# A change to a kernel

A Trainium2 kernel in Tile for eight cores. Each change is traced through the code before it is run; then its result is given, and at the end why.

## The inputs

From the reference program:

~~~python
kernel_name = 'mk_adaln_d1_jaxref_r8_888ff4'
~~~

The reference program's inputs, by name, type and shape, before any split over the cores:

~~~text
L0_attn_x: bfloat16 [1, 2048, 256]
L0_attn_rms_w: bfloat16 [256]
L0_attn_wq: bfloat16 [256, 256]
L0_attn_wk: bfloat16 [256, 64]
L0_attn_wv: bfloat16 [256, 64]
L0_attn_wo: bfloat16 [256, 256]
L0_ffn_gate_weight: bfloat16 [16, 256]
L0_ffn_e_score_correction_bias: bfloat16 [16]
L0_ffn_gate_w: bfloat16 [16, 128, 256]
L0_ffn_up_w: bfloat16 [16, 128, 256]
L0_ffn_down_w: bfloat16 [16, 256, 128]
L0_ffn_sh_gate_w: bfloat16 [256, 256]
L0_ffn_sh_up_w: bfloat16 [256, 256]
L0_ffn_sh_down_w: bfloat16 [256, 256]
L0_c: bfloat16 [1, 256]
L0_wmod: bfloat16 [256, 1536]
~~~

## The kernel

This version passes the check below.

~~~python
import ml_dtypes
import numpy as np
import concourse.bass as bass
from concourse import mybir
A = mybir.AluOpType
F = mybir.ActivationFunctionType
X = mybir.AxisListType.X
BF = mybir.dt.bfloat16
F32 = mybir.dt.float32
HF = mybir.dt.float16
AX8 = ("core_a", "core_b", "hbm")
NEG = -1e30
def input_shard_spec():
    return {
        "L0_ffn_gate_w": (AX8, None, None),
        "L0_ffn_up_w": (AX8, None, None),
        "L0_ffn_down_w": (AX8, None, None),
        "L0_ffn_sh_gate_w": (AX8, None),
        "L0_ffn_sh_up_w": (AX8, None),
        "L0_ffn_sh_down_w": (AX8, None),
    }
def _tables():
    d = np.arange(16)
    inv = 1.0 / 10000.0 ** (np.arange(0, 16, 2) / 16.0)
    sgn = np.where(d % 2 == 0, -1.0, 1.0)
    rope = np.zeros((8, 128, 896), np.float32)
    mask = np.zeros((8, 128, 288 + 512), np.float32)
    i = np.arange(32)[:, None]
    for c in range(8):
        pos = 256 * c - 64 + np.arange(320)
        ang = np.maximum(pos, 0)[None, :] * inv[d // 2][:, None]
        cos, sin = np.cos(ang), np.sin(ang) * sgn[:, None]
        q = np.concatenate([0.25 * cos[:, 64:], -0.25 * sin[:, 64:]], 0)
        rope[c, :, 0:256] = np.tile(q, (4, 1))
        rope[c, :, 256:576] = np.tile(cos, (8, 1))
        rope[c, :, 576:896] = np.tile(np.concatenate([sin, -sin], 0), (4, 1))
        jj = np.arange(96)[None, :]
        for v in range(3):
            ok = (jj >= i) & (jj <= i + 64)
            if c == 0 and v < 2:
                ok = ok & (jj >= 64 - 32 * v)
            mask[c, :, 96 * v : 96 * v + 96] = np.tile(np.where(ok, 0.0, NEG), (4, 1))
        j = np.arange(128)[None, :]
        for v in range(2):
            for t in range(2):
                qi = 32 * t + i
                ok = (j >= qi) & (j <= qi + 64)
                if c == 0 and v == 0:
                    ok = ok & (j >= 64)
                o = 288 + (v * 2 + t) * 128
                mask[c, :, o : o + 128] = np.tile(np.where(ok, 0.0, NEG), (4, 1))
    ident = np.eye(128, dtype=np.float32)
    onehot = np.tile(np.eye(32, dtype=np.float32), (4, 4))
    const = np.concatenate([ident, onehot], 1)
    b = ml_dtypes.bfloat16
    return rope.astype(np.float16), mask.astype(b), const.astype(b)
def kernel(tc, ins, outs):
    nc = tc.nc
    S, V, G, T, SP = nc.scalar, nc.vector, nc.gpsimd, nc.tensor, nc.sync
    x_d = ins["L0_attn_x"][0]
    out = outs[0]
    rope_np, mask_np, const_np = _tables()
    rope_d = nc.inline_tensor(rope_np, name="rope_t")
    mask_d = nc.inline_tensor(mask_np, name="mask_t")
    const_d = nc.inline_tensor(const_np, name="const_t")
    with (
        tc.sbuf_pool(name="sb", bufs=1) as sb,
        tc.sbuf_pool(name="wk", bufs=3) as wk,
        tc.psum_pool(name="ps", bufs=8) as ps,
        tc.tile_pool(name="dr", bufs=1, space=bass.MemoryType.DRAM) as dr,
    ):
        def bank(name, dt=F32):
            return ps.tile([128, 512 if dt == F32 else 1024], dt, name=name, tag="bk")
        def sbt(shape, dt, name):
            return sb.tile(shape, dt, name=name)
        warm = sbt([128, 512], BF, "warm")
        G.memset(warm[:], 0.0)
        epsln = sbt([128, 2], F32, "epsln")
        G.memset(epsln[:, 0:1], 1e-5)
        G.memset(epsln[:, 1:2], 1e-6)
        onesm = sbt([128, 128], BF, "onesm")
        G.memset(onesm[:], 1.0 / 256.0)
        xh = sbt([128, 256], BF, "xh")
        G.memset(xh[64:128, :], 0.0)
        gs8 = sbt([128, 2, 8], F32, "gs8")
        G.memset(gs8[:], NEG)
        vaug = sbt([128, 4, 4, 17], HF, "vaug")
        G.memset(vaug[:], 1.0)
        S.preload_act_table_set("natural_log_exp_and_others")
        pid = SP.partition_id()
        xt = sbt([128, 2, 256], BF, "xt")
        const = sbt([128, 256], BF, "const")
        crt = sbt([128, 2], BF, "crt")
        rmt = sbt([128, 2], BF, "rmt")
        gwn = sbt([32, 128], BF, "gwn")
        wmod = sbt([128, 2, 1536], BF, "wmod")
        wm_d = ins["L0_wmod"].rearrange("(c p) n -> p c n", p=128)
        natg = sbt([128, 2, 256], BF, "natg")
        natu = sbt([128, 2, 256], BF, "natu")
        natd = sbt([128, 2, 2, 128], BF, "natd")
        nats = sbt([96, 256], BF, "nats")
        wq = sbt([128, 2, 256], BF, "wq")
        wkb = sbt([128, 2, 64], BF, "wkb")
        wvb = sbt([128, 2, 64], BF, "wvb")
        wo = sbt([128, 2, 256], BF, "wo")
        rope = sbt([128, 896], HF, "rope")
        mask = sbt([128, 800], BF, "mask")
        biasb = sbt([128, 16], BF, "biasb")
        S.dma_start(out=wmod[:, :, 0:512], in_=wm_d[:, :, 0:512])
        S.dma_start(out=crt[:], in_=ins["L0_c"].rearrange("o (c p) -> p (o c)", p=128))
        S.dma_start(out=const[:], in_=const_d[:])
        SP.dma_start(out=xt[:], in_=x_d[bass.ds(pid * 256, 256), :].rearrange("(t p) f -> p t f", p=128))
        SP.dma_start(out=xh[0:64, :], in_=x_d[bass.ds(((pid + 7) % 8) * 256 + 192, 64), :])
        SP.dma_start(out=rmt[:], in_=ins["L0_attn_rms_w"].rearrange("(c p) -> p c", p=128))
        SP.dma_start(out=wkb[:], in_=ins["L0_attn_wk"].rearrange("(c p) n -> p c n", p=128))
        SP.dma_start(out=wq[:], in_=ins["L0_attn_wq"].rearrange("(c p) n -> p c n", p=128))
        SP.dma_start(out=rope[:], in_=rope_d[bass.ds(pid, 1)].rearrange("o p w -> (o p) w"))
        SP.dma_start(out=wvb[:], in_=ins["L0_attn_wv"].rearrange("(c p) n -> p c n", p=128))
        SP.dma_start(out=natg[:], in_=ins["L0_ffn_gate_w"].rearrange("n f h -> f n h"))
        SP.dma_start(out=natu[:], in_=ins["L0_ffn_up_w"].rearrange("n f h -> f n h"))
        SP.dma_start(out=wmod[:, :, 512:1536], in_=wm_d[:, :, 512:1536])
        SP.dma_start(out=mask[:], in_=mask_d[bass.ds(pid, 1)].rearrange("o p w -> (o p) w"))
        SP.dma_start(out=nats[0:32, :], in_=ins["L0_ffn_sh_gate_w"][:])
        SP.dma_start(out=nats[32:64, :], in_=ins["L0_ffn_sh_up_w"][:])
        SP.dma_start(out=nats[64:96, :], in_=ins["L0_ffn_sh_down_w"][:])
        SP.dma_start(out=natd[:], in_=ins["L0_ffn_down_w"].rearrange("n (c p) f -> p n c f", p=128))
        SP.dma_start(out=wo[:], in_=ins["L0_attn_wo"].rearrange("(c p) n -> p c n", p=128))
        SP.dma_start(out=gwn[:], in_=ins["L0_ffn_gate_weight"].rearrange("n (c p) -> (n c) p", p=128))
        SP.dma_start(
            out=biasb[:], in_=ins["L0_ffn_e_score_correction_bias"][:].partition_broadcast(128)
        )
        ident = const[:, 0:128]
        idh = sbt([128, 128], HF, "idh")
        G.tensor_copy(out=idh[:], in_=ident)
        onehot = const[:, 128:256]
        wpkA = sbt([128, 1216], BF, "wpkA")
        wpkB = sbt([128, 512], BF, "wpkB")
        wallA = sbt([128, 8, 1216], BF, "wallA")
        wallB = sbt([128, 8, 512], BF, "wallB")
        fin = [sbt([128, 256], BF, f"fin{t}") for t in range(2)]
        every = [sbt([128, 8, 256], BF, f"every{t}") for t in range(2)]
        with tc.collective(
            replica_groups=[list(range(8))],
            shared_outs=[wallA[:], wallB[:], every[0][:], every[1][:]],
            sems=4,
        ) as cc, tc.manual_schedule(
            engines={mybir.EngineType.PE, mybir.EngineType.Activation, mybir.EngineType.DVE}
        ):
            wps = bank("wps")
            def spin(k, n=256):
                for _ in range(k):
                    T.matmul(wps[:, 0:n], lhsT=warm[:, 0:128], rhs=warm[:, 0:n], start=True, stop=True)
            spin(11)
            ec = sbt([128, 2], F32, "ec")
            cs = sbt([128, 2], HF, "cs")
            S.activation(out=ec[:], in_=crt[:], func=F.Exp, scale=-1.0)
            S.activation(out=ec[:], in_=ec[:], func=F.Ln, bias=1.0)
            S.activation(out=ec[:], in_=ec[:], func=F.Exp, scale=-1.0)
            for c in range(2):
                S.mul(cs[:, c : c + 1], crt[:, c : c + 1], ec[:, c : c + 1])
            modp = bank("modp")
            for k, j in enumerate((0, 1, 2, 3)):
                for c in range(2):
                    T.matmul(modp[:, k : k + 1], lhsT=wmod[:, c, j * 128 : j * 128 + 128], rhs=cs[:, c : c + 1], start=c == 0, stop=c == 1)
            spin(6)
            st = sbt([128, 3, 6], F32, "st")
            mv = sbt([128, 3, 2], F32, "mv")
            for k, src in enumerate((xt[:, 0, :], xt[:, 1, :], xh[:])):
                V.bn_stats(out=st[:, k, :], in_=src)
            for k in range(3):
                V.bn_aggr(out=mv[:, k, :], in_=st[:, k, :])
            rstd = sbt([128, 3], F32, "rstd")
            S.activation(out=rstd[:], in_=mv[:, :, 1], func=F.Ln, bias=epsln[:, 0:1])
            S.activation(out=rstd[:], in_=rstd[:], func=F.Exp, scale=-0.5)
            xc = sbt([128, 3, 256], HF, "xc")
            dg = sbt([128, 3, 128], HF, "dg")
            for k, src in enumerate((xt[:, 0, :], xt[:, 1, :], xh[:])):
                V.tensor_scalar(out=xc[:, k, :], in0=src, scalar1=mv[:, k, 0:1], scalar2=None, op0=A.subtract)
            moda = sbt([128, 2, 2], F32, "moda")
            modr = sbt([128, 2, 2], F32, "modr")
            V.tensor_copy(out=moda[:, 0, :], in_=modp[:, 0:2])
            V.tensor_scalar(out=moda[:, 1, :], in0=modp[:, 2:4], scalar1=1.0, scalar2=None, op0=A.add)
            V.tensor_tensor(out=modr[:], in0=moda[:], in1=rmt[:].unsqueeze(1).broadcast_to([128, 2, 2]), op=A.mult)
            for k in range(3):
                V.tensor_scalar(out=dg[:, k, :], in0=ident, scalar1=rstd[:, k : k + 1], scalar2=None, op0=A.mult)
            wqA = sbt([128, 4, 2, 4, 2, 16], HF, "wqA")
            wkA = sbt([128, 2, 2, 4, 2, 16], HF, "wkA")
            wks = wkb[:].rearrange("p c (g d) -> p (c g) d", g=4)
            wkd = wkA[:].rearrange("p a c g u d -> p a u (c g) d")
            for a in range(2):
                G.tensor_copy(out=wkd[:, a, a], in_=wks)
                for e in range(2):
                    G.tensor_copy(out=wkd[:, a, 1 - a, :, e::2], in_=wks[:, :, 1 - e :: 2])
            wqs = wq[:].rearrange("p c (g r d) -> p r (c g) d", g=4, r=4)
            wqd = wqA[:].rearrange("p r c g s d -> p s r (c g) d")
            G.tensor_copy(out=wqd[:, 0], in_=wqs)
            V.tensor_copy(out=wqd[:, 1], in_=wqs)
            zT = [bank(f"zT{c}") for c in range(2)]
            for c in range(2):
                cc_ = slice(c * 128, c * 128 + 128)
                T.matmul(zT[c][:, 64:192], lhsT=xc[:, 0, cc_], rhs=dg[:, 0, :], start=True, stop=True)
                T.matmul(zT[c][:, 192:320], lhsT=xc[:, 1, cc_], rhs=dg[:, 1, :], start=True, stop=True)
                T.matmul(zT[c][:, 0:64], lhsT=xc[0:64, 2, cc_], rhs=dg[0:64, 2, 0:64], start=True, stop=True)
            pw0 = bank("pw0", BF)
            for n in range(2):
                for c in range(2):
                    T.transpose(pw0[:, (n * 2 + c) * 128 : (n * 2 + c + 1) * 128], natg[:, n, c * 128 : c * 128 + 128], ident)
            for n in range(2):
                for c in range(2):
                    o = 512 + (n * 2 + c) * 128
                    T.transpose(pw0[:, o : o + 128], natu[:, n, c * 128 : c * 128 + 128], ident)
            hT = sbt([128, 2, 320], HF, "hT")
            sq = sbt([128, 2, 320], BF, "sq")
            for c in range(2):
                S.activation(out=sq[:, c, :], in_=zT[c][:, 0:320], func=F.Square, scale=moda[:, 1, c : c + 1], bias=moda[:, 0, c : c + 1])
                V.tensor_scalar(out=hT[:, 1 - c, :], in0=zT[1 - c][:, 0:320], scalar1=modr[:, 1, 1 - c : 2 - c], scalar2=modr[:, 0, 1 - c : 2 - c], op0=A.mult, op1=A.add)
            kps = [bank("kA"), bank("kB")]
            qps = [bank("q0"), bank("q1")]
            msp = bank("msp")
            def kmm(s, c):
                T.matmul(kps[s][:, 0:320], lhsT=wkA[:, s, c].rearrange("p g u d -> p (g u d)"), rhs=hT[:, c, :], start=c == 1, stop=c == 0)
            def qmm(r):
                for c in range(2):
                    T.matmul(qps[r // 2][:, (r % 2) * 256 : (r % 2) * 256 + 256], lhsT=wqA[:, r, c].rearrange("p g s d -> p (g s d)"), rhs=hT[:, c, 64:320], start=c == 0, stop=c == 1)
            kmm(0, 1)
            kmm(1, 1)
            kmm(0, 0)
            kmm(1, 0)
            for c in range(2):
                T.matmul(msp[:, 0:320], lhsT=onesm[:], rhs=sq[:, c, :], start=c == 0, stop=c == 1)
            qmm(2)
            qmm(3)
            modq = bank("modq")
            for k in range(8):
                for c in range(2):
                    T.matmul(modq[:, k : k + 1], lhsT=wmod[:, c, (4 + k) * 128 : (5 + k) * 128], rhs=cs[:, c : c + 1], start=c == 0, stop=c == 1)
            qmm(0)
            qmm(1)
            vps = bank("vp")
            for b in range(4):
                for c in range(2):
                    T.matmul(vps[:, 256 + b : 257 + b], lhsT=sq[:, c, 64 * b : 64 * b + 128], rhs=onesm[:, 0:1], start=c == 0, stop=c == 1)
            for b in range(4):
                for c in range(2):
                    T.matmul(vps[:, b * 64 : b * 64 + 64], lhsT=hT[:, c, 64 * b : 64 * b + 128], rhs=wvb[:, c, :], start=c == 0, stop=c == 1)
            lnms = sbt([128, 320], F32, "lnms")
            rs2 = sbt([128, 320], HF, "rs2")
            S.activation(out=lnms[:], in_=msp[:, 0:320], func=F.Ln, bias=epsln[:, 1:2])
            S.activation(out=rs2[:], in_=lnms[:], func=F.Exp, scale=-0.5)
            q1s = sbt([128, 512], HF, "q1s")
            S.copy(out=q1s[:], in_=qps[1][:])
            modb = sbt([128, 8], F32, "modb")
            S.copy(out=modb[:], in_=modq[:, 0:8])
            rs2c = sbt([128, 4], F32, "rs2c")
            S.activation(out=rs2c[:], in_=vps[:, 256:260], func=F.Ln, bias=epsln[:, 1:2])
            S.activation(out=rs2c[:], in_=rs2c[:], func=F.Exp, scale=-0.5)
            k1 = sbt([128, 320], HF, "k1")
            k2 = sbt([128, 320], HF, "k2")
            khat = sbt([128, 320], HF, "khat")
            V.tensor_tensor(out=k1[:], in0=kps[0][:, 0:320], in1=rope[:, 256:576], op=A.mult)
            V.tensor_tensor(out=k2[:], in0=kps[1][:, 0:320], in1=rope[:, 576:896], op=A.mult)
            V.tensor_tensor(out=k1[:], in0=k1[:], in1=k2[:], op=A.add)
            qtab = sbt([128, 256], HF, "qtab")
            V.tensor_tensor(out=qtab[:], in0=rope[:, 0:256], in1=rs2[:, 64:320], op=A.mult)
            V.tensor_tensor(out=khat[:], in0=k1[:], in1=rs2[:], op=A.mult)
            qhat = sbt([128, 8, 4, 32], HF, "qhat")
            for h, srcq in ((0, qps[0]), (1, q1s)):
                V.tensor_tensor(
                    out=qhat[:, :, 2 * h : 2 * h + 2, :].rearrange("p c r q -> p r c q"),
                    in0=srcq[:].rearrange("p (r c q) -> p r c q", r=2, c=8),
                    in1=qtab[:].rearrange("p (c q) -> p c q", c=8).unsqueeze(1).broadcast_to([128, 2, 8, 32]),
                    op=A.mult,
                )
            V.tensor_tensor(
                out=vaug[:, :, :, 0:16], in0=vps[:, 0:256].rearrange("p (b g d) -> p b g d", b=4, g=4),
                in1=rs2c[:].unsqueeze(2).unsqueeze(3).broadcast_to([128, 4, 4, 16]), op=A.mult,
            )
            modc = modb[:].rearrange("p (a b) -> p a b", a=4)[:, 0::3]
            cbp = sbt([128, 2], F32, "cbp")
            gs = sbt([128, 2, 2], F32, "gs")
            gm = sbt([128, 2, 2], F32, "gm")
            gcol = sbt([128, 2, 2], F32, "gcol")
            gch = sbt([128, 2, 2], HF, "gch")
            G.tensor_scalar(out=gs[:], in0=modc, scalar1=0.0, scalar2=0.5, op0=A.is_ge, op1=A.subtract)
            G.tensor_scalar(out=gm[:], in0=modc, scalar1=-1.0, scalar2=0.25, op0=A.mult, op1=A.max)
            V.tensor_tensor(out=gm[:], in0=gm[:], in1=modc, op=A.max)
            V.scalar_tensor_tensor(out=gcol[:], in0=gm[:], scalar=2.0, in1=gs[:], op0=A.mult, op1=A.mult)
            G.tensor_copy(out=gch[:], in_=gcol[:])
            natdg = sbt([128, 2, 2, 128], BF, "natdg")
            for c in range(2):
                G.tensor_scalar(out=natdg[:, :, c, :], in0=natd[:, :, c, :], scalar1=gcol[:, 1, c : c + 1], scalar2=None, op0=A.mult)
            G.tensor_scalar(out=cbp[:], in0=modb[:, 4:6], scalar1=1.0, scalar2=None, op0=A.add)
            pws = bank("pws", BF)
            for c in range(2):
                T.transpose(pws[:, c * 96 : c * 96 + 96], nats[0:96, c * 128 : c * 128 + 128], const[0:96, 0:96])
            T.transpose(pws[:, 256:288], gwn[:], const[0:32, 0:32])
            S.copy(out=wpkA[:, 0:1024], in_=pw0[:, 0:1024])
            S.copy(out=wpkA[:, 1024:1216], in_=pws[:, 0:192])
            gwT = sbt([128, 2, 16], BF, "gwT")
            S.copy(out=gwT[:], in_=pws[:, 256:288].rearrange("p (n c) -> p c n", c=2))
            wincA = cc.remote_dma_broadcast_einops(wallA[:], wpkA[:], remote_sem=cc.sems[0], repeat="R p f -> S p R f")
            gbc = sbt([128, 256], F32, "gbc")
            woG = sbt([128, 2, 256], HF, "woG")
            wincB = []
            def gate_rows():
                gab = bank("gab")
                for k in range(4):
                    T.matmul(gab[:, k * 128 : k * 128 + 128], lhsT=gch[:, k // 2, k % 2 : k % 2 + 1].broadcast_to([128, 128]), rhs=idh[:], start=True, stop=True)
                V.tensor_tensor(out=woG[:], in0=wo[:], in1=gab[:, 0:256].unsqueeze(1).broadcast_to([128, 2, 256]), op=A.mult)
                return gab
            def pack_down():
                pw1 = bank("pw1", BF)
                for n in range(2):
                    for c in range(2):
                        o = (n * 2 + c) * 128
                        T.transpose(pw1[:, o : o + 128], natdg[:, n, c, :], ident)
                S.copy(out=wpkB[:], in_=pw1[:, 0:512])
                wincB.append(cc.remote_dma_broadcast_einops(wallB[:], wpkB[:], remote_sem=cc.sems[3], repeat="R p f -> S p R f"))
            negm = sbt([128, 8, 4], BF, "negm")
            def max_pass(t, gg):
                mb = {g: bank(f"mx{t}{g}") for g in gg}
                for ci in range(4):
                    c32 = 4 * t + ci
                    v = min(c32, 2)
                    for g in gg:
                        rows = slice(32 * g, 32 * g + 32)
                        T.matmul(
                            mb[g][:, ci * 96 : ci * 96 + 96],
                            lhsT=qhat[rows, c32].rearrange("p r q -> p (r q)"),
                            rhs=khat[rows, 32 * c32 : 32 * c32 + 96],
                            start=ci == 0, stop=False, skip_group_check=True, tile_position=(32 * g, 0),
                        )
                    for g in gg:
                        rows = slice(32 * g, 32 * g + 32)
                        T.matmul(
                            mb[g][:, ci * 96 : ci * 96 + 96],
                            lhsT=onehot[rows, :], rhs=mask[rows, 96 * v : 96 * v + 96],
                            start=False, stop=True, skip_group_check=True, tile_position=(32 * g, 0),
                        )
                for g in gg:
                    V.tensor_reduce(out=negm[:, 4 * t : 4 * t + 4, g], in_=mb[g][:, 0:384].rearrange("p (c k) -> p c k", c=4), axis=X, op=A.max, negate=True)
            sp = {}
            def score_t(t, gg):
                for g in gg:
                    sp[t, g] = bank(f"sc{t}{g}")
                for cj in range(2):
                    c64 = 2 * t + cj
                    for g in gg:
                        rows = slice(32 * g, 32 * g + 32)
                        T.matmul(
                            sp[t, g][:, cj * 256 : cj * 256 + 256],
                            lhsT=khat[rows, 64 * c64 : 64 * c64 + 128],
                            rhs=qhat[rows, 2 * c64 : 2 * c64 + 2].rearrange("p u r q -> p r u q"),
                            start=cj == 0, stop=False, skip_group_check=True, tile_position=(32 * g, 0),
                        )
                    for u in range(2):
                        o = 288 + (min(c64, 1) * 2 + u) * 128
                        for g in gg:
                            rows = slice(32 * g, 32 * g + 32)
                            T.matmul(
                                sp[t, g][:, cj * 256 : cj * 256 + 256].rearrange("p (r u q) -> p u r q", u=2, q=32)[:, u],
                                lhsT=mask[rows, o : o + 128], rhs=onehot[rows, :],
                                start=False, stop=False, skip_group_check=True, tile_position=(32 * g, 0),
                            )
            pts = {}
            def sub_exp(t, g):
                for cj in range(2):
                    for u in range(2):
                        c32 = 4 * t + 2 * cj + u
                        T.matmul(
                            sp[t, g][:, cj * 256 : cj * 256 + 256].rearrange("p (r u q) -> p u r q", u=2, q=32)[:, u],
                            lhsT=negm[:, c32, g : g + 1].broadcast_to([128, 128]), rhs=ident,
                            start=False, stop=True, skip_group_check=True,
                        )
                pts[t, g] = wk.tile([128, 2, 4, 64], HF, name=f"pt{g}", bufs=2)
                S.activation(out=pts[t, g][:].rearrange("p c r q -> p (c r q)"), in_=sp[t, g][:], func=F.Exp)
            x2 = {}
            def pv(t):
                pvb = bank(f"pv{t}")
                for g in range(4):
                    for r in range(4):
                        for cj in range(2):
                            T.matmul(
                                pvb[64 * cj : 64 * cj + 64, (g * 4 + r) * 17 : (g * 4 + r) * 17 + 17],
                                lhsT=pts[t, g][:, cj, r, :], rhs=vaug[:, 2 * t + cj, g, :],
                                start=True, stop=True, skip_group_check=True, tile_position=(0, 64 * cj),
                            )
                return pvb
            def pv_norm(t, pvb):
                pvv = pvb[:, 0:272].rearrange("p (h d) -> p h d", d=17)
                rden = wk.tile([128, 16], F32, name="rden", bufs=2)
                V.reciprocal(out=rden[:], in_=pvv[:, :, 16])
                at = wk.tile([128, 16, 16], HF, name="at", bufs=2)
                V.tensor_tensor(out=at[:], in0=pvv[:, :, 0:16], in1=rden[:].unsqueeze(2).broadcast_to([128, 16, 16]), op=A.mult)
                return at
            def attn_tr(t, at):
                atf = at[:].rearrange("p h d -> p (h d)")
                atp = bank(f"atp{t}", HF)
                for c in range(2):
                    T.transpose(atp[:, c * 128 : c * 128 + 128], atf[:, c * 128 : c * 128 + 128], idh[:])
                aT = wk.tile([128, 2, 128], HF, name="aT", bufs=2)
                V.tensor_copy(out=aT[:].rearrange("p c q -> p (c q)"), in_=atp[:, 0:256])
                return aT
            def attn_out(t, aT):
                op = x2[t] = bank(f"x2_{t}")
                T.matmul(op[:, 0:256], lhsT=ident, rhs=xt[:, t, :], start=True, stop=False, skip_group_check=True)
                for c in range(2):
                    T.matmul(op[:, 0:256], lhsT=aT[:, c, :], rhs=woG[:, c, :], start=False, stop=c == 1, skip_group_check=True)
            h2T = [sbt([128, 2, 128], HF, f"h2T{t}") for t in range(2)]
            def ln2_a(t):
                xx = x2[t][:, 0:256]
                st2 = wk.tile([128, 6], F32, name="st2", bufs=2)
                mv2 = wk.tile([128, 2], F32, name="mv2", bufs=2)
                V.bn_stats(out=st2[:], in_=xx)
                V.bn_aggr(out=mv2[:], in_=st2[:])
                r2 = wk.tile([128, 1], F32, name="r2", bufs=2)
                S.activation(out=r2[:], in_=mv2[:, 1:2], func=F.Ln, bias=epsln[:, 0:1])
                S.activation(out=r2[:], in_=r2[:], func=F.Exp, scale=-0.5)
                return mv2, r2
            def ln2_c(t, mv2):
                x2c = wk.tile([128, 256], HF, name="x2c", bufs=2)
                V.tensor_scalar(out=x2c[:], in0=x2[t][:, 0:256], scalar1=mv2[:, 0:1], scalar2=None, op0=A.subtract)
                return x2c
            def ln2_d(t, x2c, r2):
                dg2 = wk.tile([128, 128], HF, name="dg2", bufs=2)
                V.tensor_scalar(out=dg2[:], in0=ident, scalar1=r2[:], scalar2=None, op0=A.mult)
                z2p = [bank(f"z2p{t}{c}") for c in range(2)]
                for c in range(2):
                    T.matmul(z2p[c][:, 0:128], lhsT=x2c[:, c * 128 : c * 128 + 128], rhs=dg2[:], start=True, stop=True)
                return z2p
            def ln2_h(t, z2p):
                V.tensor_scalar(out=h2T[t][:, 0, :], in0=z2p[0][:, 0:128], scalar1=cbp[:, 0:1], scalar2=modb[:, 2:3], op0=A.mult, op1=A.add)
                if t == 0:
                    S.activation(out=h2T[t][:, 1, :], in_=z2p[1][:, 0:128], func=F.Identity, scale=cbp[:, 1:2], bias=modb[:, 3:4])
                else:
                    V.tensor_scalar(out=h2T[t][:, 1, :], in0=z2p[1][:, 0:128], scalar1=cbp[:, 1:2], scalar2=modb[:, 3:4], op0=A.mult, op1=A.add)
            sc = sbt([128, 2, 16], F32, "sc")
            sfc = sbt([128, 2, 16], F32, "sfc")
            mx = sbt([128, 2, 8], F32, "mx")
            sm = sbt([128, 2, 8], F32, "sm")
            g1 = sbt([128, 2, 4], F32, "g1")
            g2 = sbt([128, 2, 4], F32, "g2")
            top = sbt([128, 2, 8], F32, "top")
            pen = sbt([128, 2, 4], F32, "pen")
            msk = sbt([128, 2, 16], F32, "msk")
            t4 = sbt([128, 2, 8], F32, "t4")
            sel = sbt([128, 2, 16], F32, "sel")
            den = sbt([128, 2], F32, "den")
            wgt = sbt([128, 2, 16], BF, "wgt")
            wbs = sbt([128, 16, 2, 128], BF, "wbs")
            wtp = []
            def logits():
                lg = bank("lgp")
                for t in range(2):
                    for c in range(2):
                        T.matmul(lg[:, t * 16 : t * 16 + 16], lhsT=h2T[t][:, c, :], rhs=gwT[:, c, :], start=c == 0, stop=c == 1)
                return lg
            def router(lg):
                S.activation(out=sc[:].rearrange("p t n -> p (t n)"), in_=lg[:, 0:32], func=F.Tanh, scale=0.5)
                V.tensor_scalar(out=sc[:], in0=sc[:], scalar1=0.5, scalar2=0.5, op0=A.mult, op1=A.add)
                V.tensor_tensor(out=sfc[:], in0=sc[:], in1=biasb[:].unsqueeze(1).broadcast_to([128, 2, 16]), op=A.add)
                pr = sfc[:].rearrange("p t (g a e) -> p (t g a) e", g=4, a=2)
                V.tensor_tensor(out=mx[:].rearrange("p t n -> p (t n)"), in0=pr[:, :, 0], in1=pr[:, :, 1], op=A.max)
                V.tensor_tensor(out=sm[:].rearrange("p t n -> p (t n)"), in0=pr[:, :, 0], in1=pr[:, :, 1], op=A.add)
                mxv = mx[:].rearrange("p t (g a) -> p t g a", a=2)
                smv = sm[:].rearrange("p t (g a) -> p t g a", a=2)
                V.tensor_tensor(out=g1[:], in0=mxv[:, :, :, 0], in1=mxv[:, :, :, 1], op=A.add)
                V.tensor_tensor(out=g2[:], in0=smv[:, :, :, 0], in1=smv[:, :, :, 1], op=A.max)
                V.tensor_tensor(out=gs8[:, :, 0:4], in0=g1[:], in1=g2[:], op=A.max)
                for t in range(2):
                    V.max(out=top[:, t, :], in_=gs8[:, t, :])
                for t in range(2):
                    V.tensor_scalar(out=pen[:, t, :], in0=gs8[:, t, 0:4], scalar1=top[:, t, 1:2], scalar2=NEG, op0=A.is_lt, op1=A.mult)
                for t in range(2):
                    V.tensor_tensor(
                        out=msk[:, t, :].rearrange("p (g e) -> p g e", g=4), in0=sfc[:, t, :].rearrange("p (g e) -> p g e", g=4),
                        in1=pen[:, t, :].unsqueeze(2).broadcast_to([128, 4, 4]), op=A.add,
                    )
                for t in range(2):
                    V.max(out=t4[:, t, :], in_=msk[:, t, :])
                for t in range(2):
                    V.scalar_tensor_tensor(out=sel[:, t, :], in0=msk[:, t, :], scalar=t4[:, t, 3:4], in1=sc[:, t, :], op0=A.is_ge, op1=A.mult, accum_out=den[:, t : t + 1])
                V.tensor_scalar(out=den[:], in0=den[:], scalar1=1e-20, scalar2=None, op0=A.add)
                V.reciprocal(out=den[:], in_=den[:])
                for t in range(2):
                    V.tensor_scalar(out=wgt[:, t, :], in0=sel[:, t, :], scalar1=den[:, t : t + 1], scalar2=2.5, op0=A.mult, op1=A.mult)
            wT = sbt([16, 256], BF, "wT")
            wscr = dr.tile([16, 256], BF, name="wscr")
            def w_out():
                wtp = bank("wtp", BF)
                for t in range(2):
                    T.transpose(wtp[0:16, t * 128 : t * 128 + 128], wgt[:, t, :], ident)
                V.tensor_copy(out=wT[:], in_=wtp[0:16, 0:256])
                SP.dma_start(out=wscr[:], in_=wT[:])
                for h in range(2):
                    SP.dma_start(
                        out=wbs[:, 8 * h : 8 * h + 8].rearrange("p n t k -> p (n t k)"),
                        in_=wscr[8 * h : 8 * h + 8, :].rearrange("n k -> (n k)").partition_broadcast(128),
                    )
            shw = sbt([128, 2, 2, 256], BF, "shw")
            dsh = sbt([128, 2, 256], BF, "dsh")
            NP = 9
            def wslice(p, kind, e, c):
                if p == 0:
                    return shw[:, kind, c, 128 * e : 128 * e + 128]
                o = kind * 512 + (e * 2 + c) * 128
                return wallA[:, p - 1, o : o + 128]
            def dslice(p, e):
                if p == 0:
                    return dsh[:, e, :]
                return wallB[:, p - 1, e * 256 : e * 256 + 256]
            act = [sbt([128, NP, 256], BF, f"act{t}") for t in range(2)]
            acw = [sbt([128, NP, 256], BF, f"acw{t}") for t in range(2)]
            gu = {}
            def gate_up(t, p):
                bk = gu[t, p] = bank(f"gu{t}{p}")
                for kind in range(2):
                    for e in range(2):
                        o = (2 * kind + e) * 128
                        for c in range(2):
                            T.matmul(bk[:, o : o + 128], lhsT=wslice(p, kind, e, c), rhs=h2T[t][:, c, :], start=c == 0, stop=c == 1)
            def glu(t, p):
                s_ = wk.tile([128, 256], BF, name="s_")
                S.activation(out=s_[:], in_=gu[t, p][:, 0:256], func=F.Silu)
                V.tensor_tensor(out=act[t][:, p, :], in0=gu[t, p][:, 256:512], in1=s_[:], op=A.mult)
            def weigh(t, p):
                eng = G if p in (3, 6) else V
                eng.tensor_tensor(out=acw[t][:, p, :].rearrange("p (e k) -> p e k", e=2), in0=act[t][:, p, :].rearrange("p (e k) -> p e k", e=2), in1=wbs[:, 2 * p - 2 : 2 * p, t, :], op=A.mult)
            def down(t, p):
                a = act[t] if p == 0 else acw[t]
                for e in range(2):
                    T.matmul(x2[t][:, 0:256], lhsT=a[:, p, e * 128 : e * 128 + 128], rhs=dslice(p, e), start=False, stop=e == 1, skip_group_check=True)
            incs = []
            def send(t):
                S.copy(out=fin[t][:], in_=x2[t][:, 0:256])
                incs.append(cc.remote_dma_broadcast_einops(every[t][:], fin[t][:], remote_sem=cc.sems[1 + t], repeat="R p f -> S p R f"))
            junk = []
            def keep(k):
                if not junk:
                    junk.append(bank("junk"))
                for _ in range(k):
                    T.matmul(junk[0][:, 0:128], lhsT=warm[:, 0:128], rhs=warm[:, 0:128], start=True, stop=True)
            max_pass(0, range(4))
            score_t(0, range(4))
            sub_exp(0, 0)
            sub_exp(0, 1)
            max_pass(1, (0, 1))
            sub_exp(0, 2)
            sub_exp(0, 3)
            max_pass(1, (2, 3))
            score_t(1, (0, 1))
            sub_exp(1, 0)
            sub_exp(1, 1)
            gab = gate_rows()
            score_t(1, (2, 3))
            sub_exp(1, 2)
            sub_exp(1, 3)
            pv0 = pv(0)
            at0 = pv_norm(0, pv0)
            pv1 = pv(1)
            keep(2)
            aT0 = attn_tr(0, at0)
            at1 = pv_norm(1, pv1)
            keep(4)
            attn_out(0, aT0)
            mv_0, r_0 = ln2_a(0)
            keep(2)
            aT1 = attn_tr(1, at1)
            keep(3)
            attn_out(1, aT1)
            S.copy(out=gbc[:], in_=gab[:, 256:512])
            x2c0 = ln2_c(0, mv_0)
            mv_1, r_1 = ln2_a(1)
            keep(8)
            z2p0 = ln2_d(0, x2c0, r_0)
            x2c1 = ln2_c(1, mv_1)
            ln2_h(0, z2p0)
            S.preload_act_table_set("silu_and_others")
            keep(6)
            z2p1 = ln2_d(1, x2c1, r_1)
            ln2_h(1, z2p1)
            cc.wait_inc(cc.sems[0], wincA, acquire=[wallA[:]])
            for c in range(2):
                G.tensor_copy(
                    out=shw[:, :, c, :].rearrange("p k (r f) -> p k r f", r=8),
                    in_=wallA[:, :, 1024 + c * 96 : 1024 + c * 96 + 64].rearrange("p r (k f) -> p k r f", k=2),
                )
            for e in range(2):
                G.tensor_tensor(
                    out=dsh[:, e, :].rearrange("p (r f) -> p r f", r=8), in0=wallA[:, :, 1024 + e * 96 + 64 : 1024 + e * 96 + 96],
                    in1=gbc[:].rearrange("p (r f) -> p r f", r=8), op=A.mult,
                )
            pack_down()
            U = [(0, p) for p in range(NP)] + [(1, p) for p in range(NP)]
            gate_up(*U[0])
            router(logits())
            for k in range(1, 5):
                gate_up(*U[k])
            w_out()
            cc.wait_inc(cc.sems[3], wincB[0], acquire=[wallB[:]])
            late = {14: (0, 1), 15: (0, 2), 16: (0, 4), 17: (0, 5)}
            for k in range(len(U)):
                if k + 5 < len(U):
                    gate_up(*U[k + 5])
                glu(*U[k])
                if k == 13:
                    weigh(0, 3)
                    weigh(0, 6)
                if k in late:
                    weigh(*late[k])
            for t in range(2):
                for p in range(NP):
                    if p and (t or p > 6):
                        weigh(t, p)
                    down(t, p)
                send(t)
            for t in range(2):
                cc.wait_inc(cc.sems[1 + t], incs[t], acquire=[every[t][:]])
        for t in range(2):
            SP.dma_start(out=out[0].rearrange("(r t p) f -> t p r f", r=8, t=2)[t], in_=every[t][:])
~~~

## The check

Each version is built for the chip and then run in the instruction-level simulator with its race detector on. The run must end, and the outputs must be finite and agree with the reference within bounds. A version can fail by a data race, a semaphore race, a deadlock, NaN or inf, wrong values, a read of memory that it has not written, or a refusal by the build. The simulator fills memory that was never written with NaN and refuses most reads of bytes that still belong to an earlier tile. Tile gives a tile its slot at its first write; tiles of one tag take their slots in the order in which the code first writes them, while other ready work may be reordered; a deadlock over slots is found when the kernel is built.

## Change 1, to the kernel above

~~~diff
--- before.py
+++ after.py
@@ -367,11 +367,14 @@
                 for cj in range(2):
                     for u in range(2):
                         c32 = 4 * t + 2 * cj + u
-                        T.matmul(
-                            sp[t, g][:, cj * 256 : cj * 256 + 256].rearrange("p (r u q) -> p u r q", u=2, q=32)[:, u],
-                            lhsT=negm[:, c32, g : g + 1].broadcast_to([128, 128]), rhs=ident,
-                            start=False, stop=True, skip_group_check=True,
-                        )
+                        for r in range(4):
+                            rows = slice(32 * r, 32 * r + 32)
+                            o = cj * 256 + r * 64 + u * 32
+                            T.matmul(
+                                sp[t, g][:, o : o + 32],
+                                lhsT=negm[rows, c32, g : g + 1].broadcast_to([32, 128]), rhs=onehot[rows, 0:32],
+                                start=False, stop=True, skip_group_check=True, tile_position=(32 * r, 0),
+                            )
                 pts[t, g] = wk.tile([128, 2, 4, 64], HF, name=f"pt{g}", bufs=2)
                 S.activation(out=pts[t, g][:].rearrange("p c r q -> p (c r q)"), in_=sp[t, g][:], func=F.Exp)
             x2 = {}
@@ -386,10 +389,13 @@
                                 start=True, stop=True, skip_group_check=True, tile_position=(0, 64 * cj),
                             )
                 return pvb
-            def pv_norm(t, pvb):
+            late_copy = []
+            def pv_norm(t, pvb, aT=None):
                 pvv = pvb[:, 0:272].rearrange("p (h d) -> p h d", d=17)
                 rden = wk.tile([128, 16], F32, name="rden", bufs=2)
                 V.reciprocal(out=rden[:], in_=pvv[:, :, 16])
+                if t == 1:
+                    late_copy.pop()()
                 at = wk.tile([128, 16, 16], HF, name="at", bufs=2)
                 V.tensor_tensor(out=at[:], in0=pvv[:, :, 0:16], in1=rden[:].unsqueeze(2).broadcast_to([128, 16, 16]), op=A.mult)
                 return at
@@ -399,7 +405,12 @@
                 for c in range(2):
                     T.transpose(atp[:, c * 128 : c * 128 + 128], atf[:, c * 128 : c * 128 + 128], idh[:])
                 aT = wk.tile([128, 2, 128], HF, name="aT", bufs=2)
-                V.tensor_copy(out=aT[:].rearrange("p c q -> p (c q)"), in_=atp[:, 0:256])
+                def copy():
+                    V.tensor_copy(out=aT[:].rearrange("p c q -> p (c q)"), in_=atp[:, 0:256])
+                if t == 1:
+                    copy()
+                else:
+                    late_copy.append(copy)
                 return aT
             def attn_out(t, aT):
                 op = x2[t] = bank(f"x2_{t}")
@@ -456,34 +467,27 @@
                         T.matmul(lg[:, t * 16 : t * 16 + 16], lhsT=h2T[t][:, c, :], rhs=gwT[:, c, :], start=c == 0, stop=c == 1)
                 return lg
             def router(lg):
+                ops = []
                 S.activation(out=sc[:].rearrange("p t n -> p (t n)"), in_=lg[:, 0:32], func=F.Tanh, scale=0.5)
-                V.tensor_scalar(out=sc[:], in0=sc[:], scalar1=0.5, scalar2=0.5, op0=A.mult, op1=A.add)
-                V.tensor_tensor(out=sfc[:], in0=sc[:], in1=biasb[:].unsqueeze(1).broadcast_to([128, 2, 16]), op=A.add)
+                ops.append(lambda: V.tensor_scalar(out=sc[:], in0=sc[:], scalar1=0.5, scalar2=0.5, op0=A.mult, op1=A.add))
+                ops.append(lambda: V.tensor_tensor(out=sfc[:], in0=sc[:], in1=biasb[:].unsqueeze(1).broadcast_to([128, 2, 16]), op=A.add))
                 pr = sfc[:].rearrange("p t (g a e) -> p (t g a) e", g=4, a=2)
-                V.tensor_tensor(out=mx[:].rearrange("p t n -> p (t n)"), in0=pr[:, :, 0], in1=pr[:, :, 1], op=A.max)
-                V.tensor_tensor(out=sm[:].rearrange("p t n -> p (t n)"), in0=pr[:, :, 0], in1=pr[:, :, 1], op=A.add)
+                ops.append(lambda: V.tensor_tensor(out=mx[:].rearrange("p t n -> p (t n)"), in0=pr[:, :, 0], in1=pr[:, :, 1], op=A.max))
+                ops.append(lambda: V.tensor_tensor(out=sm[:].rearrange("p t n -> p (t n)"), in0=pr[:, :, 0], in1=pr[:, :, 1], op=A.add))
                 mxv = mx[:].rearrange("p t (g a) -> p t g a", a=2)
                 smv = sm[:].rearrange("p t (g a) -> p t g a", a=2)
-                V.tensor_tensor(out=g1[:], in0=mxv[:, :, :, 0], in1=mxv[:, :, :, 1], op=A.add)
-                V.tensor_tensor(out=g2[:], in0=smv[:, :, :, 0], in1=smv[:, :, :, 1], op=A.max)
-                V.tensor_tensor(out=gs8[:, :, 0:4], in0=g1[:], in1=g2[:], op=A.max)
-                for t in range(2):
-                    V.max(out=top[:, t, :], in_=gs8[:, t, :])
-                for t in range(2):
-                    V.tensor_scalar(out=pen[:, t, :], in0=gs8[:, t, 0:4], scalar1=top[:, t, 1:2], scalar2=NEG, op0=A.is_lt, op1=A.mult)
-                for t in range(2):
-                    V.tensor_tensor(
-                        out=msk[:, t, :].rearrange("p (g e) -> p g e", g=4), in0=sfc[:, t, :].rearrange("p (g e) -> p g e", g=4),
-                        in1=pen[:, t, :].unsqueeze(2).broadcast_to([128, 4, 4]), op=A.add,
-                    )
-                for t in range(2):
-                    V.max(out=t4[:, t, :], in_=msk[:, t, :])
-                for t in range(2):
-                    V.scalar_tensor_tensor(out=sel[:, t, :], in0=msk[:, t, :], scalar=t4[:, t, 3:4], in1=sc[:, t, :], op0=A.is_ge, op1=A.mult, accum_out=den[:, t : t + 1])
-                V.tensor_scalar(out=den[:], in0=den[:], scalar1=1e-20, scalar2=None, op0=A.add)
-                V.reciprocal(out=den[:], in_=den[:])
-                for t in range(2):
-                    V.tensor_scalar(out=wgt[:, t, :], in0=sel[:, t, :], scalar1=den[:, t : t + 1], scalar2=2.5, op0=A.mult, op1=A.mult)
+                ops.append(lambda: V.tensor_tensor(out=g1[:], in0=mxv[:, :, :, 0], in1=mxv[:, :, :, 1], op=A.add))
+                ops.append(lambda: V.tensor_tensor(out=g2[:], in0=smv[:, :, :, 0], in1=smv[:, :, :, 1], op=A.max))
+                ops.append(lambda: V.tensor_tensor(out=gs8[:, :, 0:4], in0=g1[:], in1=g2[:], op=A.max))
+                ops += [lambda t=t: V.max(out=top[:, t, :], in_=gs8[:, t, :]) for t in range(2)]
+                ops += [lambda t=t: V.tensor_scalar(out=pen[:, t, :], in0=gs8[:, t, 0:4], scalar1=top[:, t, 1:2], scalar2=NEG, op0=A.is_lt, op1=A.mult) for t in range(2)]
+                ops += [lambda t=t: V.tensor_tensor( out=msk[:, t, :].rearrange("p (g e) -> p g e", g=4), in0=sfc[:, t, :].rearrange("p (g e) -> p g e", g=4), in1=pen[:, t, :].unsqueeze(2).broadcast_to([128, 4, 4]), op=A.add, ) for t in range(2)]
+                ops += [lambda t=t: V.max(out=t4[:, t, :], in_=msk[:, t, :]) for t in range(2)]
+                ops += [lambda t=t: V.scalar_tensor_tensor(out=sel[:, t, :], in0=msk[:, t, :], scalar=t4[:, t, 3:4], in1=sc[:, t, :], op0=A.is_ge, op1=A.mult, accum_out=den[:, t : t + 1]) for t in range(2)]
+                ops.append(lambda: V.tensor_scalar(out=den[:], in0=den[:], scalar1=1e-20, scalar2=None, op0=A.add))
+                ops.append(lambda: V.reciprocal(out=den[:], in_=den[:]))
+                ops += [lambda t=t: V.tensor_scalar(out=wgt[:, t, :], in0=sel[:, t, :], scalar1=den[:, t : t + 1], scalar2=2.5, op0=A.mult, op1=A.mult) for t in range(2)]
+                return ops
             wT = sbt([16, 256], BF, "wT")
             wscr = dr.tile([16, 256], BF, name="wscr")
             def w_out():
@@ -541,8 +545,9 @@
                 for _ in range(k):
                     T.matmul(junk[0][:, 0:128], lhsT=warm[:, 0:128], rhs=warm[:, 0:128], start=True, stop=True)
             max_pass(0, range(4))
-            score_t(0, range(4))
+            score_t(0, (0, 1))
             sub_exp(0, 0)
+            score_t(0, (2, 3))
             sub_exp(0, 1)
             max_pass(1, (0, 1))
             sub_exp(0, 2)
@@ -550,18 +555,18 @@
             max_pass(1, (2, 3))
             score_t(1, (0, 1))
             sub_exp(1, 0)
+            score_t(1, (2, 3))
             sub_exp(1, 1)
-            gab = gate_rows()
-            score_t(1, (2, 3))
             sub_exp(1, 2)
             sub_exp(1, 3)
+            gab = gate_rows()
             pv0 = pv(0)
             at0 = pv_norm(0, pv0)
             pv1 = pv(1)
+            keep(1)
+            aT0 = attn_tr(0, at0)
+            at1 = pv_norm(1, pv1, aT0)
             keep(2)
-            aT0 = attn_tr(0, at0)
-            at1 = pv_norm(1, pv1)
-            keep(4)
             attn_out(0, aT0)
             mv_0, r_0 = ln2_a(0)
             keep(2)
@@ -570,14 +575,15 @@
             attn_out(1, aT1)
             S.copy(out=gbc[:], in_=gab[:, 256:512])
             x2c0 = ln2_c(0, mv_0)
+            pack_down()
             mv_1, r_1 = ln2_a(1)
-            keep(8)
+            keep(5)
             z2p0 = ln2_d(0, x2c0, r_0)
             x2c1 = ln2_c(1, mv_1)
+            keep(2)
+            z2p1 = ln2_d(1, x2c1, r_1)
             ln2_h(0, z2p0)
             S.preload_act_table_set("silu_and_others")
-            keep(6)
-            z2p1 = ln2_d(1, x2c1, r_1)
             ln2_h(1, z2p1)
             cc.wait_inc(cc.sems[0], wincA, acquire=[wallA[:]])
             for c in range(2):
@@ -590,27 +596,39 @@
                     out=dsh[:, e, :].rearrange("p (r f) -> p r f", r=8), in0=wallA[:, :, 1024 + e * 96 + 64 : 1024 + e * 96 + 96],
                     in1=gbc[:].rearrange("p (r f) -> p r f", r=8), op=A.mult,
                 )
-            pack_down()
             U = [(0, p) for p in range(NP)] + [(1, p) for p in range(NP)]
             gate_up(*U[0])
-            router(logits())
+            lg = logits()
+            R = router(lg)
             for k in range(1, 5):
                 gate_up(*U[k])
-            w_out()
-            cc.wait_inc(cc.sems[3], wincB[0], acquire=[wallB[:]])
-            late = {14: (0, 1), 15: (0, 2), 16: (0, 4), 17: (0, 5)}
-            for k in range(len(U)):
+            def unit(k):
                 if k + 5 < len(U):
                     gate_up(*U[k + 5])
                 glu(*U[k])
-                if k == 13:
+            for k in range(4):
+                for _ in range(4 if k == 0 else 3):
+                    R.pop(0)()
+                unit(k)
+            while R:
+                R.pop(0)()
+            w_out()
+            cc.wait_inc(cc.sems[3], wincB[0], acquire=[wallB[:]])
+            for k in range(4, len(U)):
+                unit(k)
+                if k == 12:
+                    down(0, 0)
+                if k == 14:
+                    down(1, 0)
+                if k == 16:
                     weigh(0, 3)
                     weigh(0, 6)
-                if k in late:
-                    weigh(*late[k])
+                    weigh(0, 1)
+                if k == 17:
+                    weigh(0, 2)
             for t in range(2):
-                for p in range(NP):
-                    if p and (t or p > 6):
+                for p in range(1, NP):
+                    if t or p in (4, 5, 7, 8):
                         weigh(t, p)
                     down(t, p)
                 send(t)
~~~

### Trace

1. Hunks in order.
 - `sub_exp`: one K=128 matmul per (cj, u) becomes four K=32 matmuls at `tile_position=(32 * r, 0)`, all into bank `sp[t, g]`.
 - `pv_norm` and `attn_tr`: the aT copy for t=0 is deferred through `late_copy`.
 - `router`: its Vector operations become a list of lambdas.
 - Attention schedule: `score_t(0, ...)` is split, `score_t(1, (2, 3))` and `gate_rows` move (tag `bk`), and `keep` counts change.
 - `pack_down` moves up (`pw1`, `wpkB`, `cc.sems[3]`); `z2p1` is written before `ln2_h(0)`.
 - Main loop: router operations run between units 0 to 3, `w_out` comes later, `down(t, 0)` comes earlier, and the `weigh` calls move.

2. Do the four small matmuls compute the old values? The old result at column (r, q) of half u is `negm[32r+q, c32, g]` on every output partition. The new one contracts `negm[rows, c32, g : g + 1].broadcast_to([32, 128])` with `onehot[rows, 0:32]`. `onehot` is `np.tile(np.eye(32), (4, 4))`, so rows 32r..32r+31, columns 0..31 form an identity. The output starts at `o = cj * 256 + r * 64 + u * 32`. For cj=0, u=0, r=0 it is 0..31; for cj=0, u=1, r=2 it is 160..191; for cj=1, u=1, r=3 it is 480..511, the end of the bank. This equals the rearranged `(r u q)` view. Both operands start at partition 32r, matching the tile position, and both are bf16. The arithmetic and the operand forms hold.

3. Are those four writes ordered against each other in PSUM? For t=0, g=0, cj=0, u=0 the TensorE queue holds:
 - r=0: row tile 0, columns 0..31 of `sp[0,0]`
 - r=1: row tile 32, columns 64..95
 - r=2: row tile 64, columns 128..159
 - r=3: row tile 96, columns 192..223

 Each has M=128, so each writes all four quadrants of one 2 KiB bank. Disjoint columns do not help: the Trainium skill's PSUM page says bank × quadrant is the unit, not the address. It also says different row tiles may not access one PSUM bank at the same time, and reports that two TensorE writes from different row tiles of one tiling mode into one bank × quadrant raise the collision error at four or more fp32 columns. Here there are 32.

4. Could queue order keep them apart? The skill's TensorE page says row tiles in distinct row groups run concurrently, with starts about 4 ns apart. MATMULs start and complete in program order, but that does not stop them overlapping. Between r=0 and r=1 there is no wait, no other engine's work and no full-height matmul. Tile leaves two TensorE instructions in queue order only, which is enough except across row tiles. The pattern repeats for every cj, u, g and t: 2·4·4 = 32 groups of four. A middle group (t=0, g=2, cj=1, u=0) has offsets 256, 320, 384 and 448, again one bank. The last (t=1, g=3, cj=1, u=1) has 288, 352, 416 and 480. Nothing separates the members of any group.

5. Did the earlier code have this shape elsewhere? `max_pass` uses `mb[g]` with row tile 32g, one bank per row tile; `score_t` uses `sp[t, g]` with row tile 32g only. The old `sub_exp` was full height and so occupied every row group. The new code also puts row tiles r≠g behind the `score_t` mask writes of row tile g in the same bank, for example `score_t(1, (2, 3))` followed by `sub_exp(1, 1)` and then `sub_exp(1, 2)`. The bank sharing between row tiles is new, and it is a bank conflict that nothing orders.

6. Remaining places: bank slots. At `score_t(0, (2, 3))`, four sc banks are live, and the mx banks have their `tensor_reduce` readers earlier. At `z2p1` the live banks are x2_0, x2_1 and four z2p, which is 6; `pw1` was read by the earlier `S.copy(out=wpkB[:]...)` and gab by the gbc copy. In `unit(0)`, gu 0..5 plus two x2 make 8, with lgp already read by the Tanh. At `w_out`, gu 4..8 plus two x2 plus wtp make 8. At `unit(4)`, wtp has been read and gu 4..9 plus two x2 make 8. Eight buffers suffice.

7. Is the deferred aT copy made before use? `attn_tr(0, at0)` appends `copy`; `pv_norm(1, pv1, aT0)` pops and runs it; `attn_out(0, aT0)` follows. `attn_tr(1, at1)` copies at once. Nothing reads aT unwritten.

8. Does the router list run out correctly? It has 7 + 5·2 + 2 + 2 = 21 entries. Units 0 to 3 take 4 + 3 + 3 + 3 = 13, and `while R` takes the last 8 before `w_out()` reads `wgt`. The `t=t` defaults bind each trip. List order is program order on Vector, and Tile adds the dependencies.

9. `weigh` and `down`: for t=0, p 3, 6, 1 come at k=16, p 2 at k=17, and 4, 5, 7, 8 in the tail, so each of 1..8 occurs once. For t=1 all eight are in the tail. `down(0, 0)` at k=12 follows `glu(0, 0)`; `down(1, 0)` at k=14 follows `glu(1, 0)` at k=9. `range(1, NP)` drops the second p=0. The x2 banks keep accumulating with `start=False`, after their ln2 readers.

10. `pack_down` reads `natdg`, written long before. `wincB[0]` is still filled before `cc.wait_inc(cc.sems[3], ...)`, and no reader of `wallB` precedes that wait. Sending earlier adds no second incrementer to `sems[3]`.

11. Weighing: steps 2 and 6 to 10 close. Steps 3 to 5 leave concurrent row-tile writes into one PSUM bank, first met in `sub_exp(0, 0)` and present on every schedule because the four matmuls are adjacent. The forecast is a PSUM bank conflict reported as a data race. The remaining doubt is whether the simulator's detector models row-tile overlap; if it did not, the values would come out right.

Verdict before the run: it fails with a data race (chance of passing: 23 in 100).

### Result

The version failed with a data race.

~~~text
concourse.bass_interp.WorkerRaceCondition: Worker process crashed during simulation: 1 (exit code 1), 2 (exit code 1), 3 (exit code 1), 4 (exit code 1), 5 (exit code 1), 6 (exit code 1), 7 (exit code 1), 8 (exit code 1)
Worker 1 raised bass_rust.PsumBankConflict: PSUM bank conflict (core 0): PE WRITE(sc00_432) and the earlier PE WRITE(sc00_432) both use PSUM bank 6, partitions 0-31, and nothing orders them: the earlier instruction is PE instruction #266 and engine PE is only synchronized with PE instructions through #234. PSUM collision: two Tensor Engine matmuls from different row tiles (stationary operands at SBUF partitions 0 and 32, tiling mode 32x128) write the same PSUM bank quadrant (partitions 0-127 and 0-127) without ordering. The PE array runs different row tiles of one tiling mode concurrently; on  [cut]
Prior Instruction I-446 :  PE Matmult out=[dt.float32@sc00_432_set:[[512, 128], [1, 32]]] in=[dt.bfloat16@const_122_set+128:[[256, 32], [1, 32]], dt.bfloat16@negm_367_set:[[32, 32], [0, 128]]] start_tensor_calc=False stop_tensor_calc=True tile_size=(32, 128) tile_position=(0, 0) ldweights=False  layer=timed_kernel
Current Instruction I-447 :  PE Matmult out=[dt.float32@sc00_432_set+64:[[512, 128], [1, 32]]] in=[dt.bfloat16@const_122_set+8320:[[256, 32], [1, 32]], dt.bfloat16@negm_367_set+1024:[[32, 32], [0, 128]]] start_tensor_calc=False stop_tensor_calc=True tile_size=(32, 128) tile_position=(32, 0) ldweights=False  layer=timed_kernel
Prior Instruction Traceback:
File "kernel.py", line 549, in kernel
sub_exp(0, 0)
File "kernel.py", line 373, in sub_exp
T.matmul(
~~~

## Trying a fix

Step 3 found it: I-446 and I-447 are r=0 and r=1 of its first group, writing sc00 at columns 0 and 64 in PSUM bank 6 from row tiles 0 and 32. One full-height matmul per (cj, u) supplies the missing order by removing the row-tile split.

~~~diff
--- before.py
+++ after.py
@@ -368,12 +368,9 @@
                     for u in range(2):
                         c32 = 4 * t + 2 * cj + u
-                        for r in range(4):
-                            rows = slice(32 * r, 32 * r + 32)
-                            o = cj * 256 + r * 64 + u * 32
-                            T.matmul(
-                                sp[t, g][:, o : o + 32],
-                                lhsT=negm[rows, c32, g : g + 1].broadcast_to([32, 128]), rhs=onehot[rows, 0:32],
-                                start=False, stop=True, skip_group_check=True, tile_position=(32 * r, 0),
-                            )
+                        T.matmul(
+                            sp[t, g][:, cj * 256 : cj * 256 + 256].rearrange("p (r u q) -> p u r q", u=2, q=32)[:, u],
+                            lhsT=negm[:, c32, g : g + 1].broadcast_to([128, 128]), rhs=ident,
+                            start=False, stop=True, skip_group_check=True,
+                        )
                 pts[t, g] = wk.tile([128, 2, 4, 64], HF, name=f"pt{g}", bufs=2)
                 S.activation(out=pts[t, g][:].rearrange("p c r q -> p (c r q)"), in_=sp[t, g][:], func=F.Exp)
~~~

Each score bank then receives only row tile 32g and full-height matmuls, the pattern that the passing kernel has at score_t(1, (0, 1)) and sub_exp(1, 0). No tile is added, and the count of banks still peaks at eight in unit(0), at w_out and in unit(4). The remaining risk is a fault in the moved pack_down, the router list or the early down calls that the first message hid; the recount finds none. Chance of passing: 90 in 100.

The patched version passed the check.

The pass confirms that one full-height matmul per `(cj, u)` removes the conflict; the patched version was not run on a chip. It cures the fault and adds no wait. It gives up the K=32 split in `sub_exp`, with any overlap of the four row tiles, and keeps every other hunk. The run tested those hunks together, so none is proven alone.

## Why change 1 failed

The rule is in the Trainium skill's PSUM page: different row tiles of one tiling mode may overlap, and bank × quadrant is the unit, so queue order and disjoint columns do not help. Before the change, full-height matmuls and `score_t` with only row tile 32g in `sp[t, g]` protected these lines.

A chip would be harmed too (not run): that page measures error 1004 at four or more fp32 columns per matmul, and each write has 32.

The trace in hindsight. The forecast before the first run was right, by the right cause, and steps 3 and 4 decided it. Recounted, these hold: the last group's offsets 288, 352, 416 and 480; 32 groups; 21 router operations, with 13 run in units 0 to 3 and 8 left; the bank totals of 6 and 8. The failure settles step 11's doubt: the detector does model row-tile overlap. The patched version keeps everything of the change but the `sub_exp` hunk, so its pass supports steps 6 to 10 together in the simulator. Step 5's further pairs, with `score_t` writes, are not named by the message and were removed by the same patch.

To carry over. When a full-height matmul is split into pieces with different row `tile_position` values, check that no two row tiles of one tiling mode write the same PSUM bank and quadrant with nothing but queue order between them, even at disjoint columns.
